# A change to a kernel

A Trainium2 kernel in Tile for eight cores. Each change is traced through the code before it is run; then its result is given, and at the end why.

## The inputs

From the reference program:

~~~python
kernel_name = 'mk_prb_d1_jaxref_r8_0e0523'
~~~

The reference program's inputs, by name, type and shape, before any split over the cores:

~~~text
L0_attn_x: bfloat16 [32, 256, 128]
L0_attn_Wq: bfloat16 [128, 128]
L0_attn_bq: bfloat16 [128]
L0_attn_Wk: bfloat16 [128, 128]
L0_attn_bk: bfloat16 [128]
L0_attn_Wv: bfloat16 [128, 128]
L0_attn_bv: bfloat16 [128]
L0_attn_Wl: bfloat16 [128, 128]
L0_attn_bl: bfloat16 [128]
L0_attn_Wo: bfloat16 [128, 128]
L0_attn_bo: bfloat16 [128]
L0_ffn_gate_w: bfloat16 [128, 8]
L0_ffn_gate_b: bfloat16 [8]
L0_ffn_w1: bfloat16 [8, 128, 512]
L0_ffn_b1: bfloat16 [8, 512]
L0_ffn_w2: bfloat16 [8, 512, 128]
L0_ffn_b2: bfloat16 [8, 128]
L0_ffn_ln_g: bfloat16 [128]
L0_ffn_ln_b: bfloat16 [128]
~~~

## The kernel

This version passes the check below. Lines that stand in the diff are not repeated here, as marked.

~~~python
import numpy as np
import concourse.bass as bass
from concourse import mybir
from concourse.libnrt import PhysicalAddress, get_dma_mask_from_physical, logical_to_physical_core_id
dt = mybir.dt
AF = mybir.ActivationFunctionType
ALU = mybir.AluOpType
AX = mybir.AxisListType
BF, F32, I32 = dt.bfloat16, dt.float32, dt.int32
SHARD = ("core_a", "core_b", "hbm")
NT = 8
NB = 4
NS = 23
CSH = 40.0
def input_shard_spec():
    return {"L0_attn_x": (SHARD, None, None)}
def bc(ap, axis, shape):
    return ap.unsqueeze(axis).to_broadcast(shape)
def kernel(tc, ins, outs):
    nc = tc.nc
    out = outs[0][:, :, :]
    g = {k.replace("L0_attn_", "").replace("L0_ffn_", ""): v[tuple(slice(None) for _ in v.shape)] for k, v in ins.items()}
    from contextlib import ExitStack
    with ExitStack() as es:
        sp = es.enter_context(tc.sbuf_pool(name="sb", bufs=1))
        rot = es.enter_context(tc.sbuf_pool(name="rot", bufs=3))
        ps_s = es.enter_context(tc.psum_pool(name="ps_s", bufs=2))
        ps_al = es.enter_context(tc.psum_pool(name="ps_al", bufs=1))
        ps_g = es.enter_context(tc.psum_pool(name="ps_g", bufs=1))
        ps_y = es.enter_context(tc.psum_pool(name="ps_y", bufs=1))
        dp = es.enter_context(tc.tile_pool(name="dp", bufs=1, space=bass.MemoryType.DRAM))
        def T(shape, dtype=F32, name=None):
            return sp.tile(shape, dtype, name=name)
        nc.scalar.preload_act_table_set("natural_log_exp_and_others")
        x_sb = T([128, NT, 128], BF, "x_sb")
        xv = g["x"].rearrange("b (p h) d -> p b h d", h=2)
        x4 = x_sb[:].rearrange("p (b h) d -> p b h d", h=2)
        wk = T([128, 128], BF, "wk"); wl = T([128, 128], BF, "wl"); wq = T([128, 128], BF, "wq")
        wv = T([128, 128], BF, "wv"); wo = T([128, 128], BF, "wo"); gw = T([128, 8], BF, "gw")
        bcol = T([128, 3], BF, "bcol")
        nc.sync.dma_start(out=x4[:, 0:1], in_=xv[:, 0:1])
        nc.sync.dma_start(out=wk[:], in_=g["Wk"])
        nc.sync.dma_start(out=wl[:], in_=g["Wl"])
        nc.sync.dma_start(out=wq[:], in_=g["Wq"])
        nc.sync.dma_start(out=bcol[:, 0:1], in_=g["bq"].unsqueeze(1))
        nc.sync.dma_start(out=wv[:], in_=g["Wv"])
        nc.sync.dma_start(out=x4[:, 1:4], in_=xv[:, 1:4])
        nc.sync.dma_start(out=gw[:], in_=g["gate_w"])
        gbb = T([128, 8], BF, "gbb")
        nc.sync.dma_start(out=gbb[:], in_=g["gate_b"].partition_broadcast(128))
        w1 = T([128, 8, 512], BF, "w1"); w1r = T([128, 8, 512], BF, "w1r"); w2 = T([128, 8, 4, 128], BF, "w2")
        nc.sync.dma_start(out=w1[:], in_=g["w1"].rearrange("e d f -> d e f"))
        nc.sync.dma_start(out=w1r[:], in_=g["w1"][:, 127, :].partition_broadcast(128))
        nc.sync.dma_start(out=bcol[:, 1:2], in_=g["bv"].unsqueeze(1))
        nc.sync.dma_start(out=bcol[:, 2:3], in_=g["bl"].unsqueeze(1))
        nc.sync.dma_start(out=wo[:], in_=g["Wo"])
        crow = T([1, 3, 128], BF, "crow")
# ... lines 58 to 63 stand in the diff
        nc.gpsimd.iota(iop[:], [[1, 128]], base=0, channel_multiplier=-1, allow_small_or_imprecise_dtypes=True)
        nc.vector.tensor_scalar(ident[:], iop[:], 0.0, None, op0=ALU.is_equal)
        utri = T([128, 128], BF, "utri")
        nc.vector.tensor_scalar(utri[:], iop[:], 0.0, None, op0=ALU.is_gt)
        ones = T([128, 128], BF, "ones")
        nc.vector.memset(ones[:], 1.0)
        iota8 = T([128, 8], F32, "iota8")
        nc.gpsimd.iota(iota8[:], [[1, 8]], base=0, channel_multiplier=0, allow_small_or_imprecise_dtypes=True)
        pcol = T([128, 1], I32, "pcol")
        nc.gpsimd.iota(pcol[:], [[0, 1]], base=0, channel_multiplier=1)
        pc2 = T([128, 1], I32, "pc2")
        nc.vector.tensor_scalar(pc2[:], pcol[:], 3, 3, op0=ALU.logical_shift_right, op1=ALU.bitwise_and)
        pc2f = T([128, 1], F32, "pc2f")
        nc.vector.tensor_copy(pc2f[:], pc2[:])
        msk = T([128, 4], F32, "msk"); mskb = T([128, 4], BF, "mskb")
        nc.vector.tensor_scalar(msk[:], iota8[:, 0:4], pc2f[:], None, op0=ALU.is_equal)
# ... lines 80 to 86 stand in the diff
        nc.vector.memset(epsc[:], 1e-5)
# ... lines 88 to 102 stand in the diff
            nc.vector.tensor_copy(xnT[:, t0 * 128:t1 * 128], p[:].rearrange("p a b -> p (a b)"))
        wT = T([128, 2, 128], BF, "wT")
        wkl = T([128, 2, 128], BF, "wkl")
        bqc = T([128, 1], F32, "bqc")
        bvb = T([128, 128], BF, "bvb")
# ... lines 108 to 154 stand in the diff
                    j = 2 * jp + jj
                    nc.tensor.matmul(s_ps[:, jj, kb * 256:kb * 256 + 256],
                                     lhsT=kz[32 * j:32 * j + 32, i, b * 256 + kb * 128:b * 256 + kb * 128 + 128],
                                     rhs=qT[32 * j:32 * j + 32, b * 256:b * 256 + 256], start=True, stop=True)
            P = rot.tile([128, 2, 512], BF, name="P", tag="P")
# ... lines 160 to 193 stand in the diff
        nc.vector.tensor_tensor(L8[:], bc(iota8[:], 2, [128, 8, 8]), bc(iota8[:], 1, [128, 8, 8]), op=ALU.is_ge)
        iot23 = T([1, NS], F32, "iot23")
        nc.gpsimd.iota(iot23[:], [[1, NS]], base=0, channel_multiplier=0, allow_small_or_imprecise_dtypes=True)
        stok = T([128, NS], F32, "stok"); sprob = T([128, NS], F32, "sprob"); stok_i = T([128, NS], I32, "stok_i")
        xsl = T([128, NS, 128], BF, "xsl")
        iof = T([128, 128], F32, "iof")
        nc.gpsimd.iota(iof[:], [[1, 128]], base=0, channel_multiplier=0, allow_small_or_imprecise_dtypes=True)
        iob = T([128, 128], BF, "iob")
        nc.vector.tensor_copy(iob[:], iof[:])
        t128 = T([128, 16], F32, "t128")
# ... lines 204 to 344 stand in the diff
                v = nc.tensor.value_load(eid_i[0:1, i:i + 1], min_val=0, max_val=7)
                for c in range(4):
                    nc.tensor.matmul(ye_ps[:, i - a, :], lhsT=hT[:, i, c * 128:c * 128 + 128],
                                     rhs=w2f[:, bass.ds(v * 512 + c * 128, 128)], start=(c == 0), stop=False)
                nc.tensor.matmul(ye_ps[:, i - a, :], lhsT=ones[:], rhs=b2f[:, bass.ds(v * 128, 128)], start=False, stop=True)
            nc.vector.tensor_copy(ye[:, a:z, :], ye_ps[:, 0:z - a, :])
        def combine(i, yy):
            cm = rot.tile([128, 1024], BF, name="cm", tag="cm")
            nc.vector.tensor_scalar(cm[:], iot_t[:], stok[:, i:i + 1], sprob[:, i:i + 1], op0=ALU.is_equal, op1=ALU.mult)
            for t in range(NT):
                nc.tensor.matmul(yy[t // 4][:, t % 4, :], lhsT=cm[:, t * 128:t * 128 + 128], rhs=ye[:, i, :],
                                 start=(i == 0 and t % 4 == 0), stop=(i == NS - 1), skip_group_check=True)
        zz = T([128, NT, 128], F32, "zz")
        gB = T([128, 128], F32, "gB"); cB = T([128, 128], F32, "cB")
        xc = T([128, NT, 128], F32, "xc")
        def consts():
            p0 = ps_g.tile([128, 8], F32, name="pbv", tag="g")
            nc.tensor.matmul(p0[:, 0:1], lhsT=wl[:], rhs=bcol[:, 1:2], start=True, stop=True)
            blf = T([128, 1], F32, "blf"); bvlc = T([128, 1], F32, "bvlc")
            nc.vector.tensor_copy(blf[:], bcol[:, 2:3])
            nc.vector.tensor_scalar(bvlc[:], p0[:, 0:1], blf[:], None, op0=ALU.add)
            nc.vector.tensor_scalar(bvb[:], ones[:], bvlc[:], None, op0=ALU.mult)
            p = ps_g.tile([128, 512], F32, name="pc", tag="g")
            nc.tensor.matmul(p[:, 0:128], lhsT=ones[0:1, :], rhs=crow[0:1, 2, :], start=True, stop=True)
            nc.tensor.matmul(p[:, 128:256], lhsT=bvb[:], rhs=wo[:], start=True, stop=False)
            nc.tensor.matmul(p[:, 128:256], lhsT=ones[0:1, :], rhs=crow[0:1, 0, :], start=False, stop=False)
            nc.tensor.matmul(p[:, 128:256], lhsT=ones[0:1, :], rhs=crow[0:1, 1, :], start=False, stop=True)
            nc.vector.tensor_copy(gB[:], p[:, 0:128])
            nc.vector.tensor_copy(cB[:], p[:, 128:256])
            nc.gpsimd.tensor_tensor(xc[:], x_sb[:], bc(cB[:], 1, [128, NT, 128]), op=ALU.add)
        st2 = T([128, NT, 6], F32, "st2"); mv2 = T([128, NT, 2], F32, "mv2")
        lv = T([128, NT], F32, "lv2"); rs = T([128, NT], F32, "rs2")
        zn = T([128, NT, 128], F32, "zn")
        def ffn_ln(yy):
            for t in range(NT):
                nc.vector.bn_stats(st2[:, t, :], yy[t // 4][:, t % 4, :])
                nc.vector.bn_aggr(mv2[:, t, :], st2[:, t, :])
            nc.scalar.activation(lv[:], mv2[:, :, 1], AF.Ln, bias=epsc[:])
            nc.scalar.activation(rs[:], lv[:], AF.Exp, scale=-0.5)
            for t in range(NT):
                nc.vector.tensor_scalar(zn[:, t, :], yy[t // 4][:, t % 4, :], mv2[:, t, 0:1], rs[:, t:t + 1],
                                        op0=ALU.subtract, op1=ALU.mult)
                if t % 2:
                    s2 = slice(t - 1, t + 1)
                    nc.gpsimd.tensor_tensor(zn[:, s2, :], zn[:, s2, :], bc(gB[:], 1, [128, 2, 128]), op=ALU.mult)
                    nc.gpsimd.tensor_tensor(zz[:, s2, :], zn[:, s2, :], xc[:, s2, :], op=ALU.add)
# ... lines 391 to 397 stand in the diff
            for h in range(2):
                nc.tensor.matmul(p[:, h * 128:h * 128 + 128], lhsT=attnT[:, b, h * 128:h * 128 + 128], rhs=wo[:], start=True, stop=True)
            nc.vector.tensor_tensor(mine[b][:], p[:, 0:256], zz[:, 2 * b:2 * b + 2, :].rearrange("p a d -> p (a d)"), op=ALU.add)
            for arm in tc.SwitchCoreId([mybir.EngineType.Pool], n=128):
                lg = arm.logical
                rank = lg % 8
                phys = [logical_to_physical_core_id(lg - rank + r, arm.node_id_4, trn_type="TRN2") for r in range(8)]
                masks = [get_dma_mask_from_physical(phys[r], phys[0]) for r in range(8)]
                if rank == 0:
                    if b == 0:
                        cc.wait_entry_barrier(synchronizes=[e[:] for e in every])
                    cc.wait_inc(cc.sems[b], sum(bin(m).count("1") for m in masks[1:]), acquire=[every[b][:]])
                else:
                    pa = PhysicalAddress.from_phys(phys[0])
                    cc.remote_dma(every[b][:, rank - 1, :], mine[b][:], remote_sem=cc.sems[b], pid=pa.pnc,
# ... lines 413 to 443 stand in the diff
~~~

## The check

Each version is built for the chip and then run in the instruction-level simulator with its race detector on. The run must end, and the outputs must be finite and agree with the reference within bounds. A version can fail by a data race, a semaphore race, a deadlock, NaN or inf, wrong values, a read of memory that it has not written, or a refusal by the build. The simulator fills memory that was never written with NaN and refuses most reads of bytes that still belong to an earlier tile. Tile gives a tile its slot at its first write; tiles of one tag take their slots in the order in which the code first writes them, while other ready work may be reordered; a deadlock over slots is found when the kernel is built.

## Change 1, to the kernel above

~~~diff
--- before.py
+++ after.py
@@ -58,6 +58,11 @@
         for i, n in enumerate(("bo", "ln_b", "ln_g")):
             nc.sync.dma_start(out=crow[:, i, :], in_=g[n].unsqueeze(0))
         b2p = T([128, 8, 128], BF, "b2p")
+        nc.vector.memset(b2p[:], 0.0)
+        nc.sync.dma_start(out=b2p[0:1], in_=g["b2"].unsqueeze(0))
+        xs = dp.tile([NT * 128, 128], BF, name="xs")
+        def load_w2():
+            nc.sync.dma_start(out=w2[:], in_=g["w2"].rearrange("e (c f) d -> f e c d", f=128))
         ident_np = np.eye(128, dtype=np.float32)
         ident = T([128, 128], BF, "ident")
         iop = T([128, 128], F32, "iop")
@@ -80,7 +85,6 @@
         nc.vector.tensor_scalar(mskb[:], iota8[:, 0:4], pc2f[:], None, op0=ALU.is_equal)
         pcolf = T([128, 1], F32, "pcolf")
         nc.vector.tensor_copy(pcolf[:], pcol[:])
-        xs = dp.tile([NT * 128, 128], BF, name="xs")
         st = T([128, NT, 6], F32, "st"); mv = T([128, NT, 2], F32, "mv")
         lnv = T([128, NT], F32, "lnv"); rstd = T([128, NT], F32, "rstd")
         epsc = T([128, 1], F32, "epsc")
@@ -88,15 +92,19 @@
         xn = T([128, NT, 128], BF, "xn")
         xnT = T([128, NT * 128], BF, "xnT")
         xT = T([128, NT * 128], BF, "xT")
-        def ln(t0, t1):
+        def stats(t0, t1):
             for t in range(t0, t1):
                 nc.vector.bn_stats(st[:, t, :], x_sb[:, t, :])
+            for t in range(t0, t1):
                 nc.vector.bn_aggr(mv[:, t, :], st[:, t, :])
+        def ln_rstd(t0, t1):
             nc.scalar.activation(lnv[:, t0:t1], mv[:, t0:t1, 1], AF.Ln, bias=epsc[:])
             nc.scalar.activation(rstd[:, t0:t1], lnv[:, t0:t1], AF.Exp, scale=-0.5)
+        def ln_x(eng, t0, t1):
             for t in range(t0, t1):
-                nc.vector.tensor_scalar(xn[:, t, :], x_sb[:, t, :], mv[:, t, 0:1], rstd[:, t:t + 1],
-                                        op0=ALU.subtract, op1=ALU.mult)
+                eng.tensor_scalar(xn[:, t, :], x_sb[:, t, :], mv[:, t, 0:1], rstd[:, t:t + 1],
+                                  op0=ALU.subtract, op1=ALU.mult)
+        def ln_t(t0, t1):
             p = ps_y.tile([128, t1 - t0, 128], BF, name="ptr", tag="y0")
             for t in range(t0, t1):
                 nc.tensor.transpose(p[:, t - t0, :], xn[:, t, :], ident[:])
@@ -108,47 +116,56 @@
         def wprep():
             p = ps_g.tile([128, 2, 128], BF, name="pw", tag="g")
             nc.tensor.transpose(p[:, 0, :], wk[:], ident[:])
+            nc.scalar.copy(wT[:, 0, :], p[:, 0, :])
+            nc.vector.tensor_copy(bqc[:], bcol[:, 0:1])
+            p2 = ps_al.tile([128, 256], F32, name="pw2", tag="al")
+            nc.tensor.matmul(p2[:, 0:128], lhsT=wT[:, 0, :], rhs=wl[:], start=True, stop=True)
+            nc.scalar.copy(wkl[:, 0, :], p2[:, 0:128])
+        def wprep_v():
+            p = ps_g.tile([128, 2, 128], BF, name="pwv", tag="g")
             nc.tensor.transpose(p[:, 1, :], wv[:], ident[:])
-            nc.scalar.copy(wT[:].rearrange("p a b -> p (a b)"), p[:].rearrange("p a b -> p (a b)"))
-            p2 = ps_g.tile([128, 512], F32, name="pw2", tag="g")
-            nc.tensor.matmul(p2[:, 0:128], lhsT=wT[:, 0, :], rhs=wl[:], start=True, stop=True)
+            nc.scalar.copy(wT[:, 1, :], p[:, 1, :])
+            p2 = ps_al.tile([128, 256], F32, name="pwv2", tag="al")
             nc.tensor.matmul(p2[:, 128:256], lhsT=wT[:, 1, :], rhs=wl[:], start=True, stop=True)
-            nc.scalar.copy(wkl[:].rearrange("p a b -> p (a b)"), p2[:, 0:256])
-            nc.vector.tensor_copy(bqc[:], bcol[:, 0:1])
+            nc.scalar.copy(wkl[:, 1, :], p2[:, 128:256])
         qT = T([128, NT * 128], BF, "qT")
         kT = T([128, NT * 128], BF, "kT")
         kz = T([128, 4, NT * 128], BF, "kz")
         vx = T([128, NT, 16, 9], BF, "vx")
         nc.gpsimd.memset(vx[:, :, :, 8:9], 1.0)
-        def proj(b0, b1):
-            c0, c1 = b0 * 256, b1 * 256
-            for b in range(b0, b1):
-                s, e = b * 256, b * 256 + 256
-                p = ps_y.tile([128, 512], F32, name="pq", tag="y1")
-                nc.tensor.matmul(p[:, 0:256], lhsT=wq[:], rhs=xnT[:, s:e], start=True, stop=True)
-                nc.tensor.matmul(p[:, 256:512], lhsT=wkl[:, 0, :], rhs=xnT[:, s:e], start=True, stop=True)
-                if b == 0:
-                    nc.scalar.copy(kT[:, s:e], p[:, 256:512])
-                    nc.vector.tensor_scalar(qT[:, s:e], p[:, 0:256], bqc[:], None, op0=ALU.add)
-                    for i in range(4):
-                        nc.vector.tensor_scalar(kz[:, i, s:e], kT[:, s:e], msk[:, i:i + 1], None, op0=ALU.mult)
-                else:
-                    nc.vector.tensor_copy(kT[:, s:e], p[:, 256:512])
-                    nc.vector.tensor_scalar(qT[:, s:e], p[:, 0:256], bqc[:], None, op0=ALU.add)
-                    nc.gpsimd.tensor_tensor(kz[:, :, s:e], bc(kT[:, s:e], 1, [128, 4, 256]), bc(mskb[:], 2, [128, 4, 256]),
-                                            op=ALU.mult)
-                pv = ps_y.tile([128, 512], F32, name="pv", tag="y1")
-                for h in range(2):
-                    t = 2 * b + h
-                    nc.tensor.matmul(pv[:, h * 128:h * 128 + 128], lhsT=xnT[:, t * 128:t * 128 + 128],
-                                     rhs=wkl[:, 1, :], start=True, stop=True)
-                nc.vector.tensor_copy(vx[:, 2 * b:2 * b + 2, :, 0:8].rearrange("p t h d -> p (t h) d"),
-                                      pv[:, 0:256].rearrange("p (a d) -> p a d", d=8))
+        def proj_qk(b):
+            s, e = b * 256, b * 256 + 256
+            p = ps_y.tile([128, 512], F32, name="pk", tag="y1")
+            p2 = p
+            if b == 0:
+                p2 = ps_y.tile([128, 512], F32, name="pq", tag="y0")
+            nc.tensor.matmul(p[:, 0:256], lhsT=wkl[:, 0, :], rhs=xnT[:, s:e], start=True, stop=True)
+            nc.tensor.matmul(p2[:, 256:512], lhsT=wq[:], rhs=xnT[:, s:e], start=True, stop=True)
+            if b == 0:
+                nc.scalar.activation(qT[:, s:e], p2[:, 256:512], AF.Identity, bias=bqc[:])
+                nc.vector.tensor_scalar(kz[:, 0, s:e], p[:, 0:256], msk[:, 0:1], None, op0=ALU.mult)
+                nc.scalar.copy(kT[:, s:e], p[:, 0:256])
+                for i in range(1, 4):
+                    nc.vector.tensor_scalar(kz[:, i, s:e], kT[:, s:e], msk[:, i:i + 1], None, op0=ALU.mult)
+            else:
+                nc.vector.tensor_copy(kT[:, s:e], p[:, 0:256])
+                nc.vector.tensor_scalar(qT[:, s:e], p[:, 256:512], bqc[:], None, op0=ALU.add)
+                for i in range(4):
+                    nc.vector.tensor_scalar(kz[:, i, s:e], kT[:, s:e], msk[:, i:i + 1], None, op0=ALU.mult)
+        def proj_v(b):
+            pv = ps_y.tile([128, 512], F32, name="pv", tag="y1")
+            for h in range(2):
+                t = 2 * b + h
+                nc.tensor.matmul(pv[:, h * 128:h * 128 + 128], lhsT=xnT[:, t * 128:t * 128 + 128],
+                                 rhs=wkl[:, 1, :], start=True, stop=True)
+            nc.vector.tensor_copy(vx[:, 2 * b:2 * b + 2, :, 0:8].rearrange("p t h d -> p (t h) d"),
+                                  pv[:, 0:256].rearrange("p (a d) -> p a d", d=8))
         attnT = T([128, NB, 256], BF, "attnT")
         scale = 1.0 / np.sqrt(8.0)
         cshc = T([128, 1], F32, "cshc")
         nc.vector.memset(cshc[:], -CSH)
-        def qk(b, jp, i):
+        def qk(b, u):
+            jp, i = u // 4, u % 4
             s_ps = ps_s.tile([128, 2, 512], F32, name="s_ps", tag="s")
             for kb in range(2):
                 for jj in range(2):
@@ -160,34 +177,38 @@
             nc.scalar.activation(P[:].rearrange("p a b -> p (a b)"), s_ps[:].rearrange("p a b -> p (a b)"),
                                  AF.Exp, scale=scale, bias=cshc[:])
             return P
-        def av(b, jp, i, P, o_ps):
+        def av(b, u, P, o_ps):
+            jp, i = u // 4, u % 4
             for jj in range(2):
                 h = 4 * (2 * jp + jj) + i
                 for qh in range(2):
                     for kb in range(2):
                         nc.tensor.matmul(o_ps[:, qh, h, :], lhsT=P[:, jj, kb * 256 + qh * 128:kb * 256 + qh * 128 + 128],
                                          rhs=vx[:, 2 * b + kb, h, :], start=(kb == 0), stop=(kb == 1))
+        o_sb = T([128, NB, 2, 128], BF, "o_sb")
         def norm(b, o_ps):
             r = rot.tile([128, 2, 16], F32, name="rcp", tag="rcp")
             nc.vector.reciprocal(r[:], o_ps[:, :, :, 8])
-            o = rot.tile([128, 2, 128], BF, name="o_sb", tag="o_sb")
-            nc.vector.tensor_tensor(o[:].rearrange("p t (h d) -> p (t h) d", d=8),
+            nc.vector.tensor_tensor(o_sb[:, b].rearrange("p t (h d) -> p (t h) d", d=8),
                                     o_ps[:, :, :, 0:8].rearrange("p t h d -> p (t h) d"),
                                     bc(r[:].rearrange("p t h -> p (t h)"), 2, [128, 32, 8]), op=ALU.mult)
+        def norm_t(b):
             pt = ps_g.tile([128, 2, 128], BF, name="pot", tag="g")
             for h in range(2):
-                nc.tensor.transpose(pt[:, h, :], o[:, h, :], ident[:])
+                nc.tensor.transpose(pt[:, h, :], o_sb[:, b, h, :], ident[:])
             nc.vector.tensor_copy(attnT[:, b, :], pt[:].rearrange("p a b -> p (a b)"))
-        def attn(b):
-            al = ps_al.tile([128, 2, 16, 9], F32, name="al", tag="al")
-            prev = None
-            for u in range(8):
-                P = qk(b, u // 4, u % 4)
-                if prev is not None:
-                    av(b, prev[0] // 4, prev[0] % 4, prev[1], al)
-                prev = (u, P)
-            av(b, prev[0] // 4, prev[0] % 4, prev[1], al)
-            norm(b, al)
+        class Attn:
+            def __init__(self, b, u):
+                self.b, self.u = b, u
+            def produce(self):
+                self.P = qk(self.b, self.u)
+            def consume(self):
+                if self.u == 0:
+                    als[self.b] = ps_al.tile([128, 2, 16, 9], F32, name="al", tag="al")
+                av(self.b, self.u, self.P, als[self.b])
+                if self.u == 7:
+                    norm(self.b, als[self.b])
+        als = {}
         iotaC = T([128, 8], F32, "iotaC")
         nc.gpsimd.iota(iotaC[:], [[128, 8]], base=0, channel_multiplier=0, allow_small_or_imprecise_dtypes=True)
         L8 = T([128, 8, 8], F32, "L8")
@@ -204,141 +225,130 @@
         nc.gpsimd.iota(t128[:], [[0, 2], [128, NT]], base=0, channel_multiplier=0, allow_small_or_imprecise_dtypes=True)
         eid_i = T([1, NS], I32, "eid_i")
         prob = T([128, 2, NT], F32, "prob")
-        xo = T([128, NT, 128], BF, "xo")
-        def stage_rows():
-            nc.gpsimd.tensor_copy(xo[:, :, 0:127], xn[:, :, 0:127])
-            nc.gpsimd.memset(xo[:, :, 127:128], 1.0)
-            nc.sync.dma_start(out=xs[:].rearrange("(t p) r -> p t r", p=128), in_=xo[:])
-        def route():
+        S3 = [128, NT, 8]
+        S4 = [128, 2, NT, 8]
+        S8 = [128, 8, 8]
+        R = {}
+        def xt_t():
             p = ps_y.tile([128, NT, 128], BF, name="ptr2", tag="y0")
             for t in range(NT):
                 nc.tensor.transpose(p[:, t, :], x_sb[:, t, :], ident[:])
-            nc.scalar.copy(xT[:], p[:].rearrange("p a b -> p (a b)"))
-            pg = ps_y.tile([128, 512], F32, name="pg", tag="y1")
+            nc.vector.tensor_copy(xT[:], p[:].rearrange("p a b -> p (a b)"))
+        def route_gate():
+            pg = R["pg"] = ps_y.tile([128, 512], F32, name="pg", tag="y1")
             for t in range(NT):
                 nc.tensor.matmul(pg[:, t * 8:t * 8 + 8], lhsT=xT[:, t * 128:t * 128 + 128], rhs=gw[:], start=True, stop=True)
             nc.tensor.matmul(pg[:, 64:72], lhsT=ones[:], rhs=gw[:], start=True, stop=True)
-            S3 = [128, NT, 8]
-            cs = T([128, 8], F32, "cs")
+        cs = T([128, 8], F32, "cs"); lg = T(S3, F32, "lg"); lg2 = T(S3, F32, "lg2"); lg3 = T(S3, F32, "lg3"); lg4 = T(S3, F32, "lg4")
+        mx = T(S3, F32, "mx"); mi = T(S3, dt.uint32, "mi"); mif = T([128, 2, NT], F32, "mif")
+        oh = T(S4, F32, "oh"); cum = T(S3, BF, "cum"); dv = T([128, NT], F32, "dv"); ex = T([128, NT], F32, "ex")
+        ex1 = T([128, NT], F32, "ex1")
+        def route_top():
+            pg = R["pg"]
             nc.vector.tensor_copy(cs[:], pg[:, 64:72])
-            lg = T(S3, F32, "lg")
             nc.vector.tensor_tensor(lg[:], bc(mv[:, :, 0], 2, S3), bc(cs[:], 1, S3), op=ALU.mult)
-            lg2 = T(S3, F32, "lg2")
             nc.vector.tensor_tensor(lg2[:], pg[:, 0:64].rearrange("p (t e) -> p t e", e=8), lg[:], op=ALU.subtract)
-            lg3 = T(S3, F32, "lg3")
             nc.vector.tensor_tensor(lg3[:], lg2[:], bc(rstd[:], 2, S3), op=ALU.mult)
-            lg4 = T(S3, F32, "lg4")
             nc.vector.tensor_tensor(lg4[:], lg3[:], bc(gbb[:], 1, S3), op=ALU.add)
-            mx = T(S3, F32, "mx"); mi = T(S3, dt.uint32, "mi")
-            for t in range(NT):
-                nc.vector.max_with_indices(mx[:, t, :], mi[:, t, :], lg4[:, t, :])
-            mif = T([128, 2, NT], F32, "mif")
+            for t in range(NT):
+                nc.vector.max(mx[:, t, :], lg4[:, t, :])
+            for t in range(NT):
+                nc.vector.max_index(mi[:, t, :], mx[:, t, :], lg4[:, t, :])
+            nc.vector.tensor_tensor(dv[:], mx[:, :, 1], mx[:, :, 0], op=ALU.subtract)
             nc.vector.tensor_copy(mif[:], mi[:].rearrange("p t k -> p k t")[:, 0:2, :])
-            S4 = [128, 2, NT, 8]
-            oh = T(S4, F32, "oh")
+            nc.scalar.activation(ex[:], dv[:], AF.Exp, scale=1.0 / 0.9)
             nc.vector.tensor_tensor(oh[:].rearrange("p k t e -> p (k t) e"),
                                     bc(mif[:].rearrange("p k t -> p (k t)"), 2, [128, 16, 8]),
                                     bc(iota8[:], 1, [128, 16, 8]), op=ALU.is_equal)
-            cum = T([128, 4, 16, 8], BF, "cum")
-            nc.vector.memset(cum[:], 0.0)
-            nc.vector.tensor_tensor(cum[:, 0, 8:16, :], oh[:, 0], oh[:, 1], op=ALU.add)
-            for l in range(3):
-                nc.vector.tensor_tensor(cum[:, l + 1, 8:16, :], cum[:, l, 8:16, :], cum[:, l, 8 - 2 ** l:16 - 2 ** l, :], op=ALU.add)
-            pp = ps_y.tile([128, 512], F32, name="pp", tag="y1")
-            nc.tensor.matmul(pp[:, 0:64], lhsT=utri[:], rhs=cum[:, 0, 8:16, :].rearrange("p t e -> p (t e)"), start=True, stop=False)
-            nc.tensor.matmul(pp[:, 0:64], lhsT=ones[:], rhs=cum[:, 3, 7:15, :].rearrange("p t e -> p (t e)"), start=False, stop=True)
-            pn = ps_g.tile([128, 512], F32, name="pn", tag="g")
-            nc.tensor.matmul(pn[:, 0:8], lhsT=ones[:], rhs=cum[:, 3, 15, :], start=True, stop=True)
-            dv = T([128, NT], F32, "dv")
-            nc.vector.tensor_tensor(dv[:], mx[:, :, 1], mx[:, :, 0], op=ALU.subtract)
-            ex = T([128, NT], F32, "ex")
-            nc.scalar.activation(ex[:], dv[:], AF.Exp, scale=1.0 / 0.9)
-            ex1 = T([128, NT], F32, "ex1")
-            nc.vector.tensor_scalar(ex1[:], ex[:], 1.0, None, op0=ALU.add)
-            nc.vector.reciprocal(prob[:, 0, :], ex1[:])
-            nc.vector.tensor_tensor(prob[:, 1, :], prob[:, 0, :], ex[:], op=ALU.mult)
-            nn = T([128, 8], F32, "nn")
+            nc.vector.tensor_tensor(cum[:], oh[:, 0], oh[:, 1], op=ALU.add)
+        def route_count():
+            c2 = cum[:].rearrange("p t e -> p (t e)")
+            pn = R["pn"] = ps_g.tile([128, 512], F32, name="pn", tag="g")
+            for t in range(NT):
+                nc.tensor.matmul(pn[:, 0:8], lhsT=ones[:], rhs=cum[:, t, :], start=(t == 0), stop=(t == NT - 1))
+            pp = R["pp"] = ps_y.tile([128, 512], F32, name="pp", tag="y1")
+            nc.tensor.matmul(pp[:, 0:64], lhsT=utri[:], rhs=c2, start=True, stop=False)
+            for t in range(1, NT):
+                nc.tensor.matmul(pp[:, 8 * t:64], lhsT=ones[:], rhs=c2[:, 0:64 - 8 * t], start=False, stop=(t == NT - 1))
+        nn = T([128, 8], F32, "nn"); ccm = T(S8, F32, "ccm"); ct = T([128, 8], F32, "ct"); cl = T(S8, F32, "cl")
+        en = T([128, 8], F32, "en"); sbt = T([128, 8], F32, "sbt"); pos = T(S3, F32, "pos"); po = T(S4, F32, "po")
+        sl = T([128, 16], F32, "sl"); sl_i = T([128, 16], I32, "sl_i"); lt = T([128, 2, 16], I32, "lt"); ltf = T([128, 2, 16], F32, "ltf")
+        ohl = T([128, 16, 128], BF, "ohl"); oht = T([128, 16, NS], BF, "oht"); rr = T([128, 16, 3, NS], BF, "rr")
+        ee = T([1, NS, 8], F32, "ee"); ef = T([1, NS], F32, "ef")
+        def route_slot():
+            pn, pp = R["pn"], R["pp"]
             nc.vector.tensor_copy(nn[:], pn[:, 0:8])
-            S8 = [128, 8, 8]
-            cc = T([128, 8, 8], F32, "cc")
-            nc.vector.tensor_tensor(cc[:], bc(nn[:], 2, [128, 8, 8]), bc(iotaC[:], 1, [128, 8, 8]), op=ALU.is_gt)
-            ct = T([128, 8], F32, "ct")
-            nc.vector.tensor_reduce(ct[:], cc[:], AX.X, ALU.add)
-            cl = T(S8, F32, "cl")
+            nc.vector.tensor_tensor(ccm[:], bc(nn[:], 2, S8), bc(iotaC[:], 1, S8), op=ALU.is_gt)
+            nc.vector.tensor_reduce(ct[:], ccm[:], AX.X, ALU.add)
             nc.vector.tensor_tensor(cl[:], bc(ct[:], 1, S8), L8[:], op=ALU.mult)
-            en = T([128, 8], F32, "en")
             nc.vector.tensor_reduce(en[:], cl[:], AX.X, ALU.add)
-            sb = T([128, 8], F32, "sbt")
-            nc.vector.tensor_tensor(sb[:], en[:], ct[:], op=ALU.subtract)
-            pos = T(S3, F32, "pos")
-            nc.vector.scalar_tensor_tensor(pos[:], bc(sb[:], 1, S3), 128.0, pp[:, 0:64].rearrange("p (t e) -> p t e", e=8),
+            nc.vector.tensor_tensor(sbt[:], en[:], ct[:], op=ALU.subtract)
+            nc.vector.scalar_tensor_tensor(pos[:], bc(sbt[:], 1, S3), 128.0, pp[:, 0:64].rearrange("p (t e) -> p t e", e=8),
                                            op0=ALU.mult, op1=ALU.add)
-            po = T(S4, F32, "po")
-            for k in range(2):
-                nc.vector.tensor_tensor(po[:, k], oh[:, k], pos[:], op=ALU.mult)
-            sl = T([128, 2, NT], F32, "sl")
-            nc.vector.tensor_reduce(sl[:].rearrange("p k t -> p (k t)"), po[:].rearrange("p k t e -> p (k t) e"), AX.X, ALU.add)
-            sl_i = T([128, 16], I32, "sl_i")
-            nc.vector.tensor_copy(sl_i[:], sl[:].rearrange("p k t -> p (k t)"))
-            lt = T([128, 2, 16], I32, "lt")
+            nc.vector.tensor_tensor(po[:], oh[:], bc(pos[:], 1, S4), op=ALU.mult)
+            nc.vector.tensor_reduce(sl[:], po[:].rearrange("p k t e -> p (k t) e"), AX.X, ALU.add)
+            nc.vector.tensor_copy(sl_i[:], sl[:])
             nc.vector.tensor_scalar(lt[:, 0, :], sl_i[:], 127, None, op0=ALU.bitwise_and)
             nc.vector.tensor_scalar(lt[:, 1, :], sl_i[:], 7, None, op0=ALU.logical_shift_right)
-            ltf = T([128, 2, 16], F32, "ltf")
+            nc.vector.tensor_scalar(ex1[:], ex[:], 1.0, None, op0=ALU.add)
             nc.vector.tensor_copy(ltf[:], lt[:])
-            ohl = T([128, 16, 128], BF, "ohl")
-            for kt in range(16):
-                nc.vector.tensor_scalar(ohl[:, kt, :], iob[:], ltf[:, 0, kt:kt + 1], None, op0=ALU.is_equal)
-            oht = T([128, 16, NS], BF, "oht")
+            nc.vector.reciprocal(prob[:, 0, :], ex1[:])
             nc.vector.tensor_tensor(oht[:], bc(ltf[:, 1, :], 2, [128, 16, NS]), bc(iof[:, 0:NS], 1, [128, 16, NS]), op=ALU.is_equal)
-            rr = T([128, 16, 3, NS], BF, "rr")
+            nc.vector.tensor_tensor(prob[:, 1, :], prob[:, 0, :], ex[:], op=ALU.mult)
             nc.vector.tensor_scalar(rr[:, :, 0, :], oht[:], pcolf[:], None, op0=ALU.mult)
             nc.vector.tensor_tensor(rr[:, :, 1, :], oht[:], bc(t128[:], 2, [128, 16, NS]), op=ALU.mult)
             nc.vector.tensor_tensor(rr[:, :, 2, :], oht[:], bc(prob[:].rearrange("p k t -> p (k t)"), 2, [128, 16, NS]), op=ALU.mult)
-            pz = ps_y.tile([128, 3, NS], F32, name="pz", tag="y0")
+            for kt in range(16):
+                nc.vector.tensor_scalar(ohl[:, kt, :], iob[:], ltf[:, 0, kt:kt + 1], None, op0=ALU.is_equal)
+        tlo = T([128, NS], F32, "tlo")
+        def route_list():
+            pz = R["pz"] = ps_y.tile([128, 3, NS], F32, name="pz", tag="y1")
             for kt in range(16):
                 nc.tensor.matmul(pz[:].rearrange("p a n -> p (a n)"), lhsT=ohl[:, kt, :], rhs=rr[:, kt].rearrange("p a n -> p (a n)"),
                                  start=(kt == 0), stop=(kt == 15))
+            nc.vector.tensor_copy(tlo[:], pz[:, 0, :])
+            nc.vector.tensor_tensor(stok_i[:], tlo[:], pz[:, 1, :], op=ALU.add)
+            for i in range(NS):
+                nc.gpsimd.indirect_dma_start(xsl[:, i, :], None, xs[:], bass.IndirectOffsetOnAxis(stok_i[:, i:i + 1], 0))
+            nc.vector.tensor_copy(stok[:], stok_i[:])
             nc.vector.tensor_copy(sprob[:], pz[:, 2, :])
-            tl = T([128, NS], F32, "tl")
-            nc.vector.tensor_copy(tl[:], pz[:, 0, :])
-            nc.vector.tensor_tensor(stok[:], tl[:], pz[:, 1, :], op=ALU.add)
-            nc.vector.tensor_copy(stok_i[:], stok[:])
-            ee = T([1, NS, 8], F32, "ee")
             nc.vector.tensor_tensor(ee[:], bc(iot23[:], 2, [1, NS, 8]), bc(en[0:1, :], 1, [1, NS, 8]), op=ALU.is_ge)
-            ef = T([1, NS], F32, "ef")
             nc.vector.tensor_reduce(ef[:], ee[:], AX.X, ALU.add)
             nc.vector.tensor_scalar(eid_i[:], ef[:], 7.0, None, op0=ALU.min)
-            for i in range(NS):
-                nc.gpsimd.indirect_dma_start(xsl[:, i, :], None, xs[:], bass.IndirectOffsetOnAxis(stok_i[:, i:i + 1], 0))
         w1f = T([128, 8, 512], BF, "w1f")
         w1v = w1f[:].rearrange("p e f -> p (e f)")
         w2f = w2[:].rearrange("p e c d -> p (e c d)")
         b2f = b2p[:].rearrange("p e d -> p (e d)")
         xgT = T([128, NS, 128], BF, "xgT")
+        nc.gpsimd.memset(xgT[96:128], 1.0)
         hT = T([128, NS, 512], BF, "hT")
         ye = T([128, NS, 128], BF, "ye")
         iot_t = T([128, 1024], dt.float16, "iot_t")
         nc.gpsimd.iota(iot_t[:], [[1, 1024]], base=0, channel_multiplier=0, allow_small_or_imprecise_dtypes=True)
-        def w1prep():
-            for a in range(0, 8, 2):
-                nc.gpsimd.tensor_tensor(w1f[:, a:a + 2, :], w1[:, a:a + 2, :], w1r[:, a:a + 2, :], op=ALU.subtract)
+        def w1prep(a, z):
+            for e in range(a, z):
+                nc.vector.tensor_tensor(w1f[:, e, :], w1[:, e, :], w1r[:, e, :], op=ALU.subtract)
+        def w1bias():
             nc.sync.dma_start(out=w1f[127:128, :, :], in_=g["b1"].unsqueeze(0))
-            nc.sync.dma_start(out=w2[:], in_=g["w2"].rearrange("e (c f) d -> f e c d", f=128))
-            nc.gpsimd.memset(b2p[:], 0.0)
-            nc.sync.dma_start(out=b2p[0:1], in_=g["b2"].unsqueeze(0))
         def gather(a, z):
             p = ps_g.tile([128, 4, 128], BF, name="pxg", tag="g")
             for i in range(a, z):
                 nc.tensor.transpose(p[:, i - a, :], xsl[:, i, :], ident[:])
-            nc.vector.tensor_copy(xgT[:, a:z, :], p[:, 0:z - a, :])
-        def up(a, z):
-            h_ps = ps_s.tile([128, 2, 512], F32, name="h_ps", tag="s")
-            for i in range(a, z):
-                v = nc.tensor.value_load(eid_i[0:1, i:i + 1], min_val=0, max_val=7)
-                for c in range(4):
-                    nc.tensor.matmul(h_ps[:, i - a, c * 128:c * 128 + 128], lhsT=w1v[:, bass.ds(v * 512 + c * 128, 128)],
-                                     rhs=xgT[:, i, :], start=True, stop=True)
-            nc.scalar.activation(hT[:, a:z, :].rearrange("p a b -> p (a b)"), h_ps[:, 0:z - a].rearrange("p a b -> p (a b)"), AF.Gelu)
+            nc.vector.tensor_copy(xgT[0:127, a:z, :], p[0:127, 0:z - a, :])
+        class Ffn:
+            def __init__(self, a, z):
+                self.a, self.z = a, z
+            def produce(self):
+                a, z = self.a, self.z
+                h_ps = ps_s.tile([128, 2, 512], F32, name="h_ps", tag="s")
+                for i in range(a, z):
+                    v = nc.tensor.value_load(eid_i[0:1, i:i + 1], min_val=0, max_val=7)
+                    for c in range(4):
+                        nc.tensor.matmul(h_ps[:, i - a, c * 128:c * 128 + 128], lhsT=w1v[:, bass.ds(v * 512 + c * 128, 128)],
+                                         rhs=xgT[:, i, :], start=True, stop=True)
+                nc.scalar.activation(hT[:, a:z, :].rearrange("p a b -> p (a b)"), h_ps[:, 0:z - a].rearrange("p a b -> p (a b)"), AF.Gelu)
+            def consume(self):
+                down(self.a, self.z)
         def down(a, z):
             ye_ps = ps_g.tile([128, 4, 128], F32, name="ye_ps", tag="g")
             for i in range(a, z):
@@ -391,7 +401,7 @@
         mine = [T([128, 256], BF, f"mine{b}") for b in range(NB)]
         every = [T([128, 7, 256], BF, f"every{b}") for b in range(NB)]
         for b in range(NB):
-            nc.any.memset(every[b][:], 0.0)
+            nc.vector.memset(every[b][:], 0.0)
         ov = out.rearrange("(r b) (p h) d -> b p r (h d)", b=NB, h=2)
         def final(b, cc):
             p = ps_g.tile([128, 512], F32, name="po", tag="g")
@@ -413,31 +423,98 @@
                                   routing_id=pa.rid, dma_engine_mask=masks[rank])
             nc.sync.dma_start(out=ov[b][:, 0, :], in_=mine[b][:])
             nc.sync.dma_start(out=ov[b][:, 1:8, :], in_=every[b][:])
-        ln(0, 2)
+        def store_xs():
+            nc.sync.dma_start(out=xs[:].rearrange("(t p) r -> p t r", p=128), in_=xn[:])
+        yy = []
+        def open_y():
+            yy.append(ps_y.tile([128, 4, 128], F32, name="y0", tag="y0"))
+            yy.append(ps_y.tile([128, 4, 128], F32, name="y1", tag="y1"))
+        def comb(i):
+            if not yy:
+                open_y()
+            combine(i, yy)
+        EXPSET = "natural_log_exp_and_others"
+        ffn_at = list(range(0, NS, 2))
+        NA = 4
+        jobs = [Attn(b, u) for b in range(2) for u in range(8)]
+        jobs += [Ffn(a, min(a + 2, NS)) for a in ffn_at[:NA]]
+        jobs += [Attn(2, u) for u in range(8)]
+        jobs += [Ffn(a, min(a + 2, NS)) for a in ffn_at[NA:]]
+        jobs += [Attn(3, u) for u in range(8)]
+        nj = len(jobs)
+        nA, n2, nB, n3 = 16, 16 + NA, 24 + NA, 24 + len(ffn_at)
+        fill = {n: [] for n in range(nj)}
+        def at(n, f, *a):
+            fill[n].append((f, a))
+        at(0, stats, 2, 8)
+        at(0, xt_t)
+        at(0, ln_rstd, 2, 8)
+        at(0, route_gate)
+        at(0, ln_x, nc.gpsimd, 4, 8)
+        at(1, route_top)
+        at(1, ln_x, nc.vector, 2, 4)
+        at(1, store_xs)
+        at(2, route_count)
+        at(2, ln_t, 2, 4)
+        at(3, proj_qk, 1)
+        at(3, route_slot)
+        at(4, proj_v, 1)
+        at(5, load_w2)
+        at(6, route_list)
+        at(8, norm_t, 0)
+        for q in range(4):
+            at(8 + q, w1prep, 2 * q, 2 * q + 2)
+        at(11, w1bias)
+        at(11, ln_t, 4, 8)
+        at(12, proj_qk, 2)
+        at(12, proj_v, 2)
+        at(13, proj_qk, 3)
+        at(13, proj_v, 3)
+        at(13, gather, 0, 4)
+        at(15, consts)
+        at(16, gather, 4, 8)
+        at(17, norm_t, 1)
+        at(n2, gather, 8, 12)
+        at(n2 + 3, gather, 12, 16)
+        at(n2 + 6, gather, 16, 20)
+        at(nB, gather, 20, 23)
+        for k in range(2 * NA):
+            at(n2 + k, comb, k)
+        at(nB + 1, norm_t, 2)
+        at(nB, comb, 8) if False else None
+        k = 2 * NA
+        for n in range(n3, nj):
+            for _ in range(2):
+                if k < NS:
+                    at(n, comb, k)
+                    k += 1
+        stats(0, 2)
+        ln_rstd(0, 2)
         wprep()
-        proj(0, 1)
-        ln(2, 8)
-        stage_rows()
-        route()
-        attn(0)
-        proj(1, 2)
-        w1prep()
-        consts()
-        attn(1)
-        for a in range(0, NS, 4):
-            gather(a, min(a + 4, NS))
-        for a in range(0, NS, 2):
-            up(a, min(a + 2, NS))
-            down(a, min(a + 2, NS))
-        nc.scalar.preload_act_table_set("natural_log_exp_and_others")
-        proj(2, 4)
-        attn(2)
-        yy = (ps_y.tile([128, 4, 128], F32, name="y0", tag="y0"), ps_y.tile([128, 4, 128], F32, name="y1", tag="y1"))
-        for i in range(NS):
-            combine(i, yy)
-        ffn_ln(yy)
+        ln_x(nc.vector, 0, 2)
+        ln_t(0, 2)
+        proj_qk(0)
+        def prod(n):
+            if n in (nA, nB):
+                nc.scalar.preload_act_table_set("gelu_and_others")
+            if n in (n2, n3):
+                nc.scalar.preload_act_table_set(EXPSET)
+            jobs[n].produce()
+        prod(0)
+        wprep_v()
+        prod(1)
+        proj_v(0)
         with tc.collective(replica_groups=[list(range(8))], shared_outs=[e[:] for e in every], sems=NB) as cc:
-            for b in range(3):
+            for n in range(nj):
+                if n + 2 < nj:
+                    prod(n + 2)
+                jobs[n].consume()
+                for f, a in fill[n]:
+                    f(*a)
+            while k < NS:
+                comb(k)
+                k += 1
+            ffn_ln(yy)
+            norm_t(3)
+            for b in range(4):
                 final(b, cc)
-            attn(3)
-            final(3, cc)
~~~

### Trace

1. Hunks, in order.
 - 58: `b2p` memset and row-0 DMA; DRAM tile `xs` moved up; `load_w2` defined.
 - 80: old `xs` line removed.
 - 88: `ln` split into `stats`, `ln_rstd`, `ln_x(eng)`, `ln_t` (tag y0).
 - 108: `wprep`/`wprep_v` (tags g, al); `proj_qk` (y1, and y0 for b=0); `proj_v` (y1); `qk` takes `u`.
 - 160: `o_sb` becomes one tile; `norm_t` (tag g); class `Attn` with `produce`/`consume`.
 - 204: routing split into stages with tiles in `R`; `xo` dropped; `xgT[96:128]` memset to 1; `gather` writes `xgT[0:127]`; class `Ffn`.
 - 391: memset of `every` on VectorE.
 - 413: `store_xs`, a job list with `fill` slots, a two-ahead loop, `final` for b=0..3.

2. Hunk 58. `nc.vector.memset(b2p[:], 0.0)` precedes the DMA into `b2p[0:1]`, and Tile orders the overlapping writes. `down` multiplies by `ones`, and the other rows are 0.0, so only row 0 contributes. `load_w2` runs at slot 5, before `down` at job 16.

3. LN. `ln_x` covers tiles 0..1 before the loop, 4..7 on GpSimd in slot 0, and 2..3 on VectorE in slot 1. The GpSimd call has only SBUF operands and float32 [128,1] scalars. `store_xs` comes next in slot 1, after all eight tiles of `xn` are written. The indirect loads of `xs` come in slot 6.

4. Weights. `pw2` writes and reads columns 0:128 only, `pwv2` 128:256 only. Tag al needs at most 2*16*9*4 = 1152 bytes, one bank. `als[0]` is first written in the consume of job 0, after `wprep_v`. `wkl[:, 1, :]` is written before `proj_v(0)`.

5. Slots of y1. `pp` is written in slot 2, and `proj_qk(1)` stands before `route_slot` in slot 3, which reads `pp`. Can `pk` wait for ever? Its first matmul waits for the release of `pp`, whose last reader is the `pos` instruction. That reader needs `pn`, `pp`, VectorE work and GpSimd's early iotas, nothing from `pk`. The scheduler may take this ready work first, so no cycle follows.
 After `open_y` at slot 20 nothing else writes y0 or y1; the last earlier users are in slot 13.

6. `route_count`. The first matmul covers `pp[:, 0:64]` with `start=True`; the later ones add to `8*t:64`. For t=1 this is columns 8..63 from source 0..55, for t=7 columns 56..63 from 0..7, which is the exclusive prefix over tiles. The bits are set by the first matmul, so these add. The final `stop` is on the matmul into 56:64; the Trainium skill says last_mm has no effect on the chip.

7. `route_slot`, `route_list`. `bc(pos[:], 1, S4)` has three free dimensions, which fits the 3-D patterns of a VectorE tensor_tensor. `stok_i` takes one PSUM input, `pz[:, 1, :]`. The PSUM page allows one.

8. Row 127. `xn` column 127 now goes to `xs`, but `gather` copies only `p[0:127]`, so row 127 keeps the 1.0 of the memset. `w1bias` in slot 11 follows `w1prep(6, 8)` in the same slot. The product is the intended one wherever `gather` has run.

9. Job numbers. `nA = 16`, `NA = 4`, so jobs 16..19 are `Ffn` with a = 0, 2, 4, 6; n2 = 20; nB = 28; n3 = 24 + 12 = 36; nj = 44. The loop body is `prod(n + 2)`, then `jobs[n].consume()`, then `fill[n]`.
 P lives for jobs n, n+1 and n+2, three slots of `rot`; `s_ps` has two slots, each released by its ScalarE read. These hold.

10. Attention readiness. Job 8 is produced at n=6; `proj_qk(1)` is in slot 3. Job 20 is produced at n=18; `proj_qk(2)` is in slot 12. Job 36 is produced at n=34; `proj_qk(3)` is in slot 13. `norm_t(1)` in slot 17 follows job 15.

11. Ffn readiness: is each `gather` issued before the `produce` that reads it?
 - Job 16 (tiles 0, 1) is produced at n=14, job 17 (tiles 2, 3) at n=15; `at(13, gather, 0, 4)` is earlier.
 - Job 18 (tiles 4, 5) is produced at n=16, at the top of the body. `at(16, gather, 4, 8)` is in `fill[16]`, which runs after `prod(18)` and after the consume of job 16.
 - Job 19 (tiles 6, 7) is produced at n=17, after slot 16.
 - Job 28 (tiles 8, 9) is produced at n=26; gather 8..12 is in slot 20. Job 30 (12, 13) at n=28; slot 23. Job 32 (16, 17) at n=30; slot 26. Job 34 (20, 21) at n=32; slot 28.
 Only job 18 is ahead of its data.

12. What job 18 reads. `rhs=xgT[:, i, :]` for i = 4 and 5 takes all 128 partitions. Before it, the writes to `xgT` are `nc.gpsimd.memset(xgT[96:128], 1.0)` and the copy of tiles 0..3 to `xgT[0:127, 0:4, :]`. Partitions 0..95 of tiles 4 and 5 have no writer. Could reordering rescue it? Program order makes the later copy a write after this read, and Tile tracks it as such: the copy waits for the matmuls. So every schedule reads unwritten bytes. `xgT` has one slot in a bufs=1 pool under its own name, so no rotated tile supplies the bytes.

13. Consequence. The unwritten bytes are NaN, and enter `h_ps`, `hT[:, 4:6]`, `ye` and, through `combine`, every row of `yy`; a zero weight does not remove a NaN. The order is fixed, so it is no race.

14. The tail. `comb(0..7)` are in slots 20..27, after the consumes of jobs 16..19; 8..22 fill slots 36..43 two at a time. `final` for b=0..3 keeps one semaphore per b, and the entry barrier remains at b == 0. Nothing there comes earlier than job 18.

15. Weighing. The certain fault is the read of `xgT[:, 4:6, :]` by job 18 before `gather(4, 8)`, met in the middle of the loop on any schedule. The NaN in the results is its effect. The forecast is a failure by a read of memory that was never written, with NaN as the neighbouring description.

Verdict before the run: it reads memory that it has not written, or goes out of bounds (chance of passing: 4 in 100).

### Result

The version read memory that it had not written, or went out of bounds.

~~~text
concourse.bass_interp.WorkerFailure: Worker process crashed during simulation: 1 (exit code 1), 2 (exit code 1), 3 (exit code 1), 4 (exit code 1), 5 (exit code 1), 6 (exit code 1), 7 (exit code 1), 8 (exit code 1)
Worker 1 raised RuntimeError: Attempt to read data for sbuf tensor xgT_243 (id: 94) accessed memory that's partially uninitialized
(The other workers' errors are in this exception's `raised`, and on stderr.)
~~~

## Trying a fix

Steps 11 and 12 found it: `xgT_243` (id 94) is `xgT`, which job 18 reads for tiles 4 and 5 before `gather(4, 8)`. Worker 1 is quoted; all 8 crashed. The gather must be issued by slot 15, before `prod(18)` at n=16.

~~~diff
--- before.py
+++ after.py
@@ -473,5 +473,5 @@
         at(13, gather, 0, 4)
         at(15, consts)
-        at(16, gather, 4, 8)
+        at(15, gather, 4, 8)
         at(17, norm_t, 1)
         at(n2, gather, 8, 12)
~~~

Slot 15 ends before `prod(18)`, so tiles 4 to 7 of `xgT` are written before jobs 18 and 19 read them. `xsl` is loaded since slot 6. Tag g now goes `pc`, `pxg`, `ye_ps`, each with readers that need nothing later, and no tile is added. The later gathers already precede their jobs. What remains is the tail that the crash kept from running: combine, `ffn_ln`, the sends and the numeric bounds. Chance of passing: 88 in 100.

The patched version passed the check.

The run confirms that the order was the one fault the check sees; the patched version was not run on a chip. The patch cures it: slot 15 is the last that ends before `prod(18)`. The gather now stands before job 16's consume, so in the one slot of tag g `ye_ps` waits for the copy out of `pxg`, where before `pxg` waited for the copy out of `ye_ps`. The printed slots of the other `gather` calls need no mending, and no hunk was tested alone.

## Why change 1 failed

Tile takes a dependency from the order of the code, so a producer must be written before its reader; a copy written later waits behind the read instead of feeding it. The rule comes from that tracking, and the check's refusal of unwritten reads shows the breach. Before the change, one loop issued all `gather` calls before the first `up`, which protected these lines.

A chip, not run, would be harmed: the matmul would take leftover SBUF bytes in partitions 0 to 95, and the memset's 1.0 in partitions 96 to 126, as activations, and `ye` tiles 4 and 5 would be wrong.

The trace in hindsight. Steps 11 and 12 decided it, by setting the slot of each `gather` against the iteration that produces its reader.

Step 13 runs past the check: "enter `h_ps`, `hT[:, 4:6]`, `ye`" describes a spread that did not occur in the run, because the simulator stopped at the read itself. Step 15 repeats this with "The NaN in the results is its effect": the run gave no results. Step 5's "may take this ready work first" rests on the reordering that the check states, and it held: the failing build reached simulation, so no slot deadlock was found, and the patched version ran to its end.

To carry over. When a loop is changed to issue work two jobs ahead of its fill slots, check for every job that the filler writing its operand sits in a slot before job number minus two.
